# A change to a kernel

A Trainium2 kernel in raw Bass. Each change is traced through the code before it is run; then its result is given, and at the end why.

## The inputs

From the reference program:

~~~python
kernel_name = 'mk_gnn_ffn_d1_gnn_r16_01e7d6'
~~~

The reference program's inputs, by name, type and shape:

~~~text
x: float32 [625, 512]
src: int32 [10625]
dst: int32 [10625]
L0_gnn_eps: float32 []
L0_gnn_W1: float32 [512, 1024]
L0_gnn_b1: float32 [1024]
L0_gnn_g1: float32 [1024]
L0_gnn_be1: float32 [1024]
L0_gnn_W2: float32 [1024, 512]
L0_gnn_b2: float32 [512]
L0_gnn_g2: float32 [512]
L0_gnn_be2: float32 [512]
L0_ffn_Wr: float32 [512, 64]
L0_ffn_sWg: float32 [2, 512, 512]
L0_ffn_sWu: float32 [2, 512, 512]
L0_ffn_sWd: float32 [2, 512, 512]
L0_ffn_Wg: float32 [64, 512, 512]
L0_ffn_Wu: float32 [64, 512, 512]
L0_ffn_Wd: float32 [64, 512, 512]
~~~

## The kernel

This version passes the check below. Parts that the changes do not touch are left out, as marked.

~~~python
import concourse.bass as bass
from concourse import mybir
from contextlib import ExitStack
f32 = mybir.dt.float32
f32r = mybir.dt.float32r
bf16 = mybir.dt.bfloat16
i16 = mybir.dt.int16
i32 = mybir.dt.int32
u32 = mybir.dt.uint32
ALU = mybir.AluOpType
ACT = mybir.ActivationFunctionType
AX = mybir.AxisListType
def gnn_moe_kernel(nc, x_in, src_in, dst_in, eps_in, W1, b1, g1, be1, W2, b2, g2, be2,
                   Wr, sWg, sWu, sWd, Wg, Wu, Wd, out):
    N, D = x_in.shape
    NE = src_in.shape[0]
    H = W1.shape[1]
    E = Wg.shape[0]
    NS = sWg.shape[0]
    TOPK = 6
    EPS = 1e-5
    P = 125
    T = N // P
    C = NE // P
    assert N == T * P and NE == C * P and D == 512 and H == 2 * D and E == 64
    KD = D // 128
    KH = H // 128
    U = 11
    CP = -(-C // U) * U
    HALF = 314
    NP = 2 * HALF
    CAP = 88
    TILES = -(-N // CAP)
    ROWS = TILES * CAP
    DUMMY = N
    TAB = DUMMY + CAP
    MAXOV = 128
    NR = 9
    NSH = NS * T
    ITEM0 = 4 + 3 * NS
    ITEMS = ITEM0 + 3 * E
    ctx = ExitStack()
    with ctx:
        base = [-(-nc.sbuf_base // 64) * 64]
        def region(size):
            at = base[0]
            base[0] = at + -(-size // 64) * 64
            assert base[0] <= nc.sbuf_usable_end, base[0]
            return at
        class Region:
            def __init__(self, size):
                self.start, self.end = region(size), 0
                self.end = base[0]
                self.at = self.start
            def rewind(self):
                self.at = self.start
            def place(self, name, shape, dt):
                n = mybir.dt.size(dt)
                for s in shape[1:]:
                    n *= s
                t = nc.alloc_sbuf_tensor_at(name, shape, dt, offset=self.at)
                self.at += -(-n // 32) * 32
                assert self.at <= self.end, (name, self.at - self.end)
                return t
        rMisc = Region(11136)
# ... lines 66 to 71 left out
        rOh = Region(CP * N * 2)
# ... lines 73 to 79 left out
        before = m("before", [P, P], bf16)
# ... lines 81 to 92 left out
        after = m("after", [C, 1], f32)
# ... lines 94 to 96 left out
        blen = m("blen", [1, T], f32)
        brow_i = m("brow_i", [1, 3 * T], i32)
        dcol = m("dcol", [P, CP], f32)
        scol = m("scol", [P, CP], f32)
        st6 = m("st6", [128, T, 6], f32)
        mv = m("mv", [128, T, 2], f32)
        veps = m("veps", [128, T], f32)
        vroot = m("vroot", [128, T], f32)
        rstd = m("rstd", [128, T], f32)
        vtmp = m("vtmp", [128, T], f32)
        marks = m("marks", [1, T + 2], f32)
        bscale = m("bscale", [128, KH + KD], f32)
        bshift = m("bshift", [128, KH + KD], f32)
        ovrow = m("ovrow", [1, 2 * MAXOV + 1], i32)
        lidx = m("lidx", [CAP, 1], i32)
        gidx = [m(f"gidx{i}", [CAP, 1], i32) for i in range(2)]
        sidx = [m(f"sidx{i}", [CAP, 1], i32) for i in range(2)]
        wr_f = m("wr_f", [128, KD, E], f32)
        wr_hi = m("wr_hi", [128, KD, E], f32r)
        wr_lo = m("wr_lo", [128, KD, E], f32r)
        x_sb = rX.place("x_sb", [P, T, D], f32)
        h0 = rH0.place("h0", [P, T, D], f32)
        rH0.rewind()
        xn = rH0.place("xn", [P, T, D], f32)
        rH0.rewind()
        raw7 = rH0.place("raw7", [128, KD, 512], f32)
        aT = [rAT.place(f"aT{i}", [P, T, P], f32) for i in range(2)]
        ablk = rAT.place("ablk", [P, N], f32)
        rAT.rewind()
        raw8 = rAT.place("raw8", [128, KD, 512], f32)
        rAT.rewind()
        lpre = rAT.place("lpre", [E, ROWS, 2], f32)
        rAT.rewind()
        zb = rAT.place("zb", [128, 2, NP], f32)
        rAT.rewind()
        z2 = rAT.place("z2", [128, KD, NP], f32)
        rAT.rewind()
        ohk = rAT.place("ohk", [P, TOPK, T, E], bf16)
# ... lines 135 to 138 left out
        rHT.rewind()
        xnT_hi = rHT.place("xnT_hi", [128, KD, NP], f32r)
        xnT_lo = rHT.place("xnT_lo", [128, KD, NP], f32r)
        raw = [rRaw.place(f"raw{i}", [128, KD, 512], f32) for i in range(2)]
        win = rWin.place("win", [P, CP, P], bf16)
        rWin.rewind()
        r1_hi = rWin.place("r1_hi", [128, KH, NP], f32r)
        rWin.rewind()
        hs = [rWin.place(f"hs{i}", [128, D], f32) for i in range(2)]
        ysb = [rWin.place(f"ysb{i}", [CAP, D], f32) for i in range(2)]
        hTj_hi = rWin.place("hTj_hi", [128, KD, 128], f32r)
        hTj_lo = rWin.place("hTj_lo", [128, KD, 128], f32r)
        raw6 = rWin.place("raw6", [128, KD, 512], f32)
        oh = rOh.place("oh", [P, CP, N], bf16)
        rOh.rewind()
        raw += [rOh.place(f"raw{i}", [128, KD, 512], f32) for i in range(2, 6)]
        raw += [raw6, raw7, raw8]
        wt_hi = [rOh.place(f"wt_hi{i}", [128, KD, 512], f32r) for i in range(3)]
        wt_lo = [rOh.place(f"wt_lo{i}", [128, KD, 512], f32r) for i in range(3)]
        tail = rOh.at
        r1_lo = rOh.place("r1_lo", [128, KH, NP], f32r)
        rOh.at = tail
        xg = [rOh.place(f"xg{i}", [CAP, D], f32) for i in range(2)]
        xT_hi = [rOh.place(f"xT_hi{i}", [128, KD, CAP], f32r) for i in range(2)]
        xT_lo = [rOh.place(f"xT_lo{i}", [128, KD, CAP], f32r) for i in range(2)]
        lgT = rOh.place("lgT", [E, NP], f32)
        prob = rOh.place("prob", [P, T, E], f32)
        maskb = rOh.place("maskb", [P, T, E], bf16)
        slotv = rOh.place("slotv", [P, T, E], f32)
        top8 = rOh.place("top8", [P, T, 8], f32)
        top8i = rOh.place("top8i", [P, T, 8], u32)
        top8f = rOh.place("top8f", [P, T, 8], f32)
        psum1 = rOh.place("psum1", [P, 5, T], f32)
        dest = rOh.place("dest", [P, TOPK, T], f32)
        dest_i = rOh.place("dest_i", [P, TOPK * T], i32)
        pair = rOh.place("pair", [P, TOPK * T, 2], f32)
        extra = rOh.place("extra", [128, E], f32)
        incl = rOh.place("incl", [128, E], f32)
        one64 = rOh.place("one64", [128, E], f32)
        cmp64 = rOh.place("cmp64", [128, E], f32)
        prod64 = rOh.place("prod64", [128, E], f32)
        ocol = rOh.place("ocol", [128, 6], f32)
        idx_sb = rOh.place("idx_sb", [CAP, E], i32)
        gate_sb = rOh.place("gate_sb", [CAP, E], f32)
# ... lines 183 to 191 left out
        ps = ctx.enter_context(nc.psum_tensor("ps", [128, 8, 512], f32))
        x_tab = nc.dram_tensor("x_tab", [TAB, D], f32, kind="Internal").ap()
        out_tab = nc.dram_tensor("out_tab", [TAB, D], f32, kind="Internal").ap()
        slots = nc.dram_tensor("slots", [E * ROWS, 2], f32, kind="Internal").ap()
        def sem(name):
            return ctx.enter_context(nc.semaphore(name))
        s_edges, s_x, s_vec, s_eps, s_wr = (sem(n) for n in
                                            ("edges_in", "x_in", "vectors_in", "eps_in", "router_in"))
        s_raw = [sem(f"raw_in{i}") for i in range(NR)]
        s_pre = sem("prefilled")
        s_cst = sem("constants")
        s_v = sem("vector_step")
        s_a = sem("scalar_step")
        s_edgef, s_edgeT, s_bnd, s_bndT, s_bmx, s_bmxT, s_brow = (sem(n) for n in (
            "edges_float", "edges_T", "bounds", "bounds_T", "bounds_max", "bounds_row_T", "block_rows"))
        s_vecT, s_oh, s_win, s_adj, s_atc, s_at, s_h0 = (sem(n) for n in (
            "vectors_T", "onehot_src", "windows", "adjacency", "aT_copied", "aT_ready", "h0_ready"))
        s_ac, s_aT = sem("A_copied"), sem("A_transposed")
        s_agg, s_hhiT, s_hT = (sem(n) for n in ("aggregated", "hT_hi_ready", "hT_ready"))
        s_var, s_root = sem("variance"), sem("root")
        s_z, s_zc, s_sc, s_r, s_rhi, s_rlo = (sem(n) for n in (
            "z_product", "z_copied", "bn_scale", "relu_done", "relu_hi", "relu_lo"))
        s_h2T, s_x1 = sem("h2_T"), sem("x1_piece")
        s_xn, s_xnp, s_xnhi, s_xnlo = sem("xn_tile"), sem("xn_T"), sem("xnT_hi"), sem("xnT_lo")
        s_xtab, s_lgT, s_lgTc, s_lg = sem("x_tab_out"), sem("logits_T"), sem("logits_T_copied"), sem("logits")
        s_nmx, s_exp, s_mask, s_pos, s_dest = (sem(n) for n in ("neg_max", "exps", "mask", "positions", "dest"))
        s_sct, s_lst, s_lstT, s_idx = (sem(n) for n in ("slots_out", "slots_in", "slots_T", "index_ready"))
        s_ovc, s_ovT, s_ov = sem("extra_cols"), sem("extra_T"), sem("extra_ready")
        s_acc = sem("base_sum")
        s_hi, s_lo = sem("weights_hi"), sem("weights_lo")
        s_g, s_u, s_th, s_d, s_tx = (sem(n) for n in ("gate_product", "up_product", "h_T", "down_product", "x_T"))
        s_silu, s_mul, s_hhi, s_hlo, s_y = (sem(n) for n in ("silu_done", "h_done", "h_hi", "h_lo", "y_ready"))
        s_xg = [sem(f"x_gathered{i}") for i in range(2)]
        s_xhi, s_xlo = sem("x_hi"), sem("x_lo")
        s_col = sem("index_column")
        s_go = sem("indirect_let_through")
        s_tab, s_scat, s_lc, s_li, s_out = (sem(n) for n in (
            "out_tab_base", "y_added", "extra_slots_in", "extra_index", "out_done"))
        W1v = W1.rearrange("(k p) n -> p k n", p=128)
        W2v = W2.rearrange("(k p) n -> p k n", p=128)
        first = [W1v[:, :, 0:512], W1v[:, :, 512:1024], W2v[:, 0:KD, :], W2v[:, KD:KH, :]]
        for s in range(NS):
            first += [w[s].rearrange("(k p) n -> p k n", p=128) for w in (sWg, sWu, sWd)]
        experts = [w.rearrange("e (k p) n -> e p k n", p=128) for w in (Wg, Wu, Wd)]
        G_, U_, D_ = 1, 2, 0
        PAIRS = (E - 2) // 2
        SIX = 6
        ROUNDS = (E - 4) // SIX
        assert 3 * SIX % NR == 0 and SIX % 2 == 0 and ROUNDS * SIX == E - 4
        uses = [len([i for i in range(ITEMS) if i % NR == s]) for s in range(NR)]
        def item_of(r, j):
            return ITEM0 + 3 * j - 1 + r
        def slot_of(r, j):
            return item_of(r, j) % NR
        def count_of(r, j, i=None):
            first_round = 16 * (item_of(r, j) // NR + 1)
            return first_round if i is None else i * (16 * 3 * SIX // NR) + first_round
# ... lines 249 to 271 left out
            def load_step(j, c):
                for r in range(3):
                    slot = slot_of(r, c)
                    sp.wait_ge(s_lo, item_of(r, j) - NR + 1)
                    sp.dma_start(raw[slot][:], experts[r][j if r < 2 else j - 1]).then_inc(s_raw[slot], 16)
# ... lines 277 to 295 left out
        def _(pool):
# ... lines 297 to 321 left out
            g.memset(ones_b[:], 1.0).then_inc(s_cst, 1)
            pool.wait_ge(s_xn, T)
            g.dma_start(x_tab[0:N, :].rearrange("(t p) d -> p t d", p=P), xn[:]).then_inc(s_xtab, 16)
            pool.wait_ge(s_z, KH + KD)
# ... lines 326 to 339 left out
            def gather(j, h, copies):
                g.tensor_copy(gidx[h][:], idx_sb[:, bass.ds(j, 1)]).then_inc(s_col, 1)
                pool.wait_ge(s_col, copies)
                pool.sem_inc(s_go, 1)
                g.indirect_dma_start(out=xg[h][:], out_offset=None, in_=x_tab,
                                     in_offset=bass.IndirectOffsetOnAxis(ap=gidx[h][:].bitcast(u32), axis=0)
                                     ).then_inc(s_xg[h], 16)
            def scatter(j, h, copies):
                g.tensor_copy(sidx[h][:], idx_sb[:, bass.ds(j, 1)]).then_inc(s_col, 1)
                pool.wait_ge(s_col, copies)
                pool.wait_ge(s_y, j + (NSH + 1))
                if not isinstance(j, int) or j >= 1:
                    pool.wait_ge(s_scat, j * 16)
                pool.sem_inc(s_go, 1)
                g.indirect_dma_start(out=out_tab, out_offset=bass.IndirectOffsetOnAxis(ap=sidx[h][:].bitcast(u32), axis=0),
                                     in_=ysb[h][:], in_offset=None, compute_op=ALU.add).then_inc(s_scat, 16)
# ... lines 356 to 379 left out
            with pool.If(total > 0):
                with pool.Fori(0, total) as o:
                    at = pool.value_load(ovrow[0:1, bass.ds(o + MAXOV, 1)], min_val=0, max_val=E * ROWS - CAP)
                    g.dma_start(lcol[:], slots[bass.ds(at, CAP), :]).then_inc(s_lc, 16)
                    pool.wait_ge(s_li, o + 1)
                    pool.sem_inc(s_go, 1)
                    g.indirect_dma_start(out=xg[0][:], out_offset=None, in_=x_tab,
                                         in_offset=bass.IndirectOffsetOnAxis(ap=lidx[:, 0:1].bitcast(u32), axis=0)
                                         ).then_inc(s_xg[0], 16)
                    pool.wait_ge(s_y, o + (NSH + E + 1))
                    pool.sem_inc(s_go, 1)
                    g.indirect_dma_start(out=out_tab, out_offset=bass.IndirectOffsetOnAxis(ap=lidx[:, 0:1].bitcast(u32), axis=0),
                                         in_=ysb[0][:], in_offset=None, compute_op=ALU.add).then_inc(s_scat, 16)
                    pool.wait_ge(s_scat, o * 16 + 16 * (E + 1))
        @block.scalar
        def _(act):
            sc = nc.scalar
            at = 0
            for v, k in ((b1, KH), (g1, KH), (be1, KH), (b2, KD), (g2, KD), (be2, KD)):
                act.dma_start(vrows[at:at + k, :], v.rearrange("(k p) -> k p", p=128)).then_inc(s_vec, 16)
                at += k
            act.dma_start(eps_sb[:], eps_in).then_inc(s_eps, 16)
            act.dma_start(wr_f[:], Wr.rearrange("(k p) e -> p k e", p=128)).then_inc(s_wr, 16)
            act.wait_ge(s_wr, 16)
            sc.activation(wr_hi[:], wr_f[:], ACT.Copy).then_inc(s_hi, 1)
            def split_hi(slot, use, buf):
                act.wait_ge(s_raw[slot], use)
                sc.activation(wt_hi[buf][:], raw[slot][:], ACT.Copy).then_inc(s_hi, 1)
            def a_copy(b):
                act.wait_ge(s_adj, b + 1)
                if b == 0:
                    act.wait_ge(s_pre, 48)
                else:
                    act.wait_ge(s_aT, b)
                q = 2 * (b % 2)
                sc.activation(ablk[:, 0:4 * P], ps[0:P, q, 0:4 * P], ACT.Copy).then_inc(s_ac, 1)
                sc.activation(ablk[:, 4 * P:N], ps[0:P, q + 1, 0:P], ACT.Copy).then_inc(s_ac, 1)
            def at_copy(b):
                act.wait_ge(s_aT, b + 1)
                if b >= 2:
                    act.wait_ge(s_agg, b - 1)
                sc.activation(aT[b % 2][:, 0:4, :], ps[0:P, 4, 0:4 * P].rearrange("p (s n) -> p s n", s=4),
                              ACT.Copy).then_inc(s_atc, 1)
                sc.activation(aT[b % 2][:, 4, :], ps[0:P, 7, 0:P], ACT.Copy).then_inc(s_atc, 1)
            def agg_hi(b):
                act.wait_ge(s_agg, b + 1)
                sc.activation(hT_hi[:, :, b * P:(b + 1) * P],
                              ps[:, 5, 0:KD * P].rearrange("p (k n) -> p k n", k=KD), ACT.Copy).then_inc(s_hhiT, 1)
            a_copy(0)
            for b in range(1, T):
                a_copy(b)
                at_copy(b - 1)
                if b == 1:
                    act.wait_ge(s_var, 1)
                    sc.activation(vroot[0:P, :], veps[0:P, :], ACT.Sqrt).then_inc(s_root, 1)
                if b >= 2:
                    agg_hi(b - 2)
# ... lines 437 to 442 left out
            def z_copy(i, dst, bias):
                act.wait_ge(s_z, i + 1)
                q = 2 * (i % 2)
                sc.activation(dst.rearrange("p (h n) -> p h n", h=2), ps[:, q:q + 2, 0:HALF], ACT.Identity,
                              bias=vcols[:, bias:bias + 1]).then_inc(s_zc, 1)
            act.wait_ge(s_vecT, 2)
            act.wait_ge(s_at, T)
            act.wait_ge(s_agg, T)
            z_copy(0, zb[:, 0, :], 0)
            for f in range(KH):
                act.wait_ge(s_var, 2 + f)
                sc.activation(vroot[:, 0:1], veps[:, 0:1], ACT.Sqrt).then_inc(s_root, 1)
                if f + 1 < KH:
                    if f >= 1:
                        act.wait_ge(s_rlo, f)
                    z_copy(f + 1, zb[:, (f + 1) % 2, :], f + 1)
                act.wait_ge(s_sc, f + 1)
                sc.activation(zb[:, f % 2, :], zb[:, f % 2, :], ACT.Relu, bias=bshift[:, f:f + 1],
                              scale=bscale[:, f:f + 1]).then_inc(s_r, 1)
                act.wait_ge(s_r, f + 1)
                sc.activation(r1_hi[:, f, :], zb[:, f % 2, :], ACT.Copy).then_inc(s_rhi, 1)
                if f == 4:
                    act.wait_ge(s_z, 4)
                    split_hi(3, 16, 0)
            act.wait_ge(s_z, KH)
            split_hi(4, 16, G_)
            act.wait_ge(s_rlo, KH)
            z_copy(KH, z2[:, 0, :], 3 * KH)
            for d in range(KD):
                i = KH + d
                act.wait_ge(s_var, 2 + i)
                sc.activation(vroot[:, 0:1], veps[:, 0:1], ACT.Sqrt).then_inc(s_root, 1)
                if d + 1 < KD:
                    z_copy(i + 1, z2[:, d + 1, :], 3 * KH + d + 1)
                act.wait_ge(s_sc, i + 1)
                sc.activation(z2[:, d, :], z2[:, d, :], ACT.Relu, bias=bshift[:, i:i + 1],
                              scale=bscale[:, i:i + 1]).then_inc(s_r, 1)
            split_hi(5, 16, U_)
            split_hi(6, 16, D_)
            act.wait_ge(s_var, 2 + KH + KD)
            sc.activation(vroot[0:P, :], veps[0:P, :], ACT.Sqrt).then_inc(s_root, 1)
            for t in range(T):
                act.wait_ge(s_xnp, t + 1)
                sc.activation(xnT_hi[:, :, t * P:(t + 1) * P],
                              ps[:, t % 2, 0:KD * P].rearrange("p (k n) -> p k n", k=KD), ACT.Copy).then_inc(s_xnhi, 1)
            act.wait_ge(s_lgT, 1)
            sc.activation(lgT[:].rearrange("p (h n) -> p h n", h=2), ps[0:E, 2:4, 0:HALF], ACT.Copy).then_inc(s_lgTc, 1)
            act.wait_ge(s_nmx, 1)
            for t in range(T):
                sc.activation(prob[:, t, :], ps[0:P, 4, t * E:(t + 1) * E], ACT.Exp, bias=psum1[:, 0, t:t + 1],
                              accum_out=psum1[:, 1, t:t + 1]).then_inc(s_exp, 1)
            def silu(J, h, m_):
                act.wait_ge(s_g, J + 1)
                if not isinstance(J, int) or J >= 2:
                    act.wait_ge(s_th, J - 1)
                sc.activation(hs[h][0:m_, :], ps[0:m_, 0, :], ACT.Silu).then_inc(s_silu, 1)
            def h_hi(J, m_):
                act.wait_ge(s_th, J + 1)
                if not isinstance(J, int) or J >= 1:
                    act.wait_ge(s_d, J)
                sc.activation(hTj_hi[:, :, 0:m_], ps[:, 3, 0:KD * m_].rearrange("p (k n) -> p k n", k=KD),
                              ACT.Copy).then_inc(s_hhi, 1)
            for q in range(NSH):
                silu(q, q % 2, P)
                if q == T - 1:
# ... lines 508 to 521 left out
            def x_hi(j, h):
                act.wait_ge(s_tx, j + 1)
                if not isinstance(j, int) or j >= 2:
                    act.wait_ge(s_u, j + (NSH - 1))
                sc.activation(xT_hi[h][:], ps[:, 5, 0:KD * CAP].rearrange("p (k n) -> p k n", k=KD),
                              ACT.Copy).then_inc(s_xhi, 1)
            def y_copy(j, h, gate):
                act.wait_ge(s_d, j + (NSH + 1))
                if not isinstance(j, int) or j >= 2:
                    act.wait_ge(s_scat, j * 16 - 16)
                sc.activation(ysb[h][:], ps[0:CAP, 2, :], ACT.Copy, scale=gate).then_inc(s_y, 1)
            x_hi(0, 0)
            h_hi(NSH - 1, P)
            def step(j, c, i=None):
                J = j + NSH
# ... lines 537 to 562 left out
            with act.If(total > 0):
                with act.Fori(0, total) as o:
                    for r, buf in enumerate((G_, U_, D_)):
                        act.wait_ge(s_raw[r], o * 16 + 16 * (uses[r] + 1))
                        act.wait_ge(s_d, o + (NSH + E))
                        sc.activation(wt_hi[buf][:], raw[r][:], ACT.Copy).then_inc(s_hi, 1)
                    x_hi(o + E, 0)
                    silu(o + (NSH + E), 0, CAP)
# ... lines 571 to 574 left out
        def _(dve):
            v = nc.vector
            n_v = [0]
            def link(ins):
                n_v[0] += 1
                ins.then_inc(s_v, 1)
                dve.wait_ge(s_v, n_v[0])
# ... lines 582 to 589 left out
            v.tensor_reduce(cmin[:], dstf[:], axis=AX.X, op=ALU.min)
            link(v.tensor_reduce(cmax[:], dstf[:], axis=AX.X, op=ALU.max))
            dve.wait_ge(s_cst, 7)
            link(v.tensor_scalar(touch[:], blk_hi[0:C, :], cmin[:], None, ALU.is_gt))
# ... lines 594 to 601 left out
            def sources(a, b):
                for c in range(a, b):
                    v.tensor_scalar(oh[:, c, :], iota16[0:P, :], scol[:, c:c + 1], None, ALU.is_equal).then_inc(s_oh, 1)
            FIRST = 2
            sources(0, 9)
            dve.wait_ge(s_bndT, 1)
            v.tensor_reduce(bmax[:], ps[0:2 * T, 7, 0:C], axis=AX.X, op=ALU.max).then_inc(s_bmx, 1)
            sources(9, FIRST * U)
            dve.wait_ge(s_bmxT, 1)
            link(v.tensor_scalar(brow[:, 0:T], ps[0:1, 7, 128:128 + T], -1.0, float(C), ALU.mult, ALU.add))
            link(v.tensor_scalar(brow[:, 0:T], brow[:, 0:T], float(C - 1), None, ALU.min))
            link(v.tensor_tensor(blen[:], ps[0:1, 7, 128 + T:128 + 2 * T], brow[:, 0:T], ALU.subtract))
            link(v.tensor_tensor(cnt_cmp[:], blen[:].unsqueeze(2).broadcast_to([1, T, CP // U]),
                                 steps[:].unsqueeze(1).broadcast_to([1, T, CP // U]), ALU.is_gt))
            link(v.tensor_reduce(brow[:, T:2 * T], cnt_cmp[:], axis=AX.X, op=ALU.add))
            link(v.tensor_scalar(brow[:, T:2 * T], brow[:, T:2 * T], 1.0, None, ALU.max))
            link(v.tensor_scalar(blen[:], brow[:, T:2 * T], float(-U), float(CP), ALU.mult, ALU.add))
            link(v.tensor_tensor(brow[:, 0:T], brow[:, 0:T], blen[:], ALU.min))
# ... lines 620 to 623 left out
            link(v.tensor_reduce(brow[:, 2 * T:3 * T], cnt_cmp[:], axis=AX.X, op=ALU.add))
            link(v.tensor_scalar(brow[:, 2 * T:3 * T], brow[:, 2 * T:3 * T], float(FIRST), None, ALU.max))
            for b in range(2 * T + 1, 3 * T):
                link(v.tensor_tensor(brow[:, b:b + 1], brow[:, b:b + 1], brow[:, b - 1:b], ALU.max))
            v.tensor_copy(brow_i[:], brow[:]).then_inc(s_brow, 1)
            dve.wait_ge(s_brow, 1)
            def more_sources(b):
                made = FIRST if b == 0 else dve.value_load(brow_i[0:1, 2 * T + b - 1:2 * T + b],
                                                           min_val=FIRST, max_val=CP // U)
                want = dve.value_load(brow_i[0:1, 2 * T + b:2 * T + b + 1], min_val=FIRST, max_val=CP // U)
                with dve.If(want > made):
                    with dve.Fori(0, want - made) as i:
                        for u in range(U):
                            c = nc.s_assert_within((i + made) * U + u, u, CP - U + u,
                                                   skip_runtime_bounds_check_because="groups made <= CP / U")
                            v.tensor_scalar(oh[:, bass.ds(c, 1), :].rearrange("p a n -> p (a n)"), iota16[0:P, :],
                                            scol[:, bass.ds(c, 1)], None, ALU.is_equal).then_inc(s_oh, 1)
            def windows(b):
                lo = dve.value_load(brow_i[0:1, b:b + 1], min_val=0, max_val=C - 1)
                n = dve.value_load(brow_i[0:1, T + b:T + b + 1], min_val=1, max_val=CP // U)
                if b >= 1:
                    dve.wait_ge(s_adj, b)
                with dve.Fori(0, n) as i:
                    c = nc.s_assert_within(lo + i * U, 0, CP - U,
                                           skip_runtime_bounds_check_because="lo + U n <= CP")
                    v.tensor_tensor(win[:, bass.ds(i * U, U), :],
                                    iota16[0:P, b * P:(b + 1) * P].unsqueeze(1).broadcast_to([P, U, P]),
                                    dcol[:, bass.ds(c, U)].unsqueeze(2).broadcast_to([P, U, P]),
                                    ALU.is_equal).then_inc(s_win, 1)
            def newton(n, m_):
                link(v.reciprocal(rstd[0:m_, 0:n], vroot[0:m_, 0:n]))
                link(v.tensor_tensor(vtmp[0:m_, 0:n], rstd[0:m_, 0:n], rstd[0:m_, 0:n], ALU.mult))
                link(v.tensor_tensor(vtmp[0:m_, 0:n], vtmp[0:m_, 0:n], veps[0:m_, 0:n], ALU.mult))
                link(v.tensor_scalar(vtmp[0:m_, 0:n], vtmp[0:m_, 0:n], -0.5, 1.5, ALU.mult, ALU.add))
                link(v.tensor_tensor(rstd[0:m_, 0:n], rstd[0:m_, 0:n], vtmp[0:m_, 0:n], ALU.mult))
            def layernorm(dst, src, roots, done):
# ... lines 660 to 664 left out
                link(v.memset(marks[:, T:T + 1], 0.0))
                v.tensor_scalar(veps[0:P, :], mv[0:P, :, 1], EPS, None, ALU.add).then_inc(s_var, 1)
                dve.wait_ge(s_root, roots)
                newton(T, P)
                for t in range(T):
                    v.tensor_scalar(dst[:, t, :], src[:, t, :], mv[0:P, t, 0:1], rstd[0:P, t:t + 1],
                                    ALU.subtract, ALU.mult).then_inc(done, 1)
            windows(0)
            more_sources(0)
            more_sources(1)
            windows(1)
            more_sources(2)
            windows(2)
            dve.wait_ge(s_x, 16)
            layernorm(h0, x_sb, 1, s_h0)
            dve.wait_ge(s_vecT, 2)
            v.tensor_copy(vcols[:], ps[:, 6, 256:256 + 3 * (KH + KD)])
            link(v.tensor_scalar(eps1[:], ps[0:P, 6, 300:301], 1.0, None, ALU.add))
            dve.wait_ge(s_hi, 1)
            v.tensor_tensor(wr_lo[:], wr_f[:], wr_hi[:].bitcast(f32), ALU.subtract).then_inc(s_vecT, 1)
            def at_diag(b):
                dve.wait_ge(s_atc, 2 * b + 2)
                sl = aT[b % 2][:, b, :]
                v.scalar_tensor_tensor(sl, ident[0:P, 0:P], eps1[:], sl, ALU.mult, ALU.add).then_inc(s_at, 1)
            def agg_lo(b):
                dve.wait_ge(s_hhiT, b + 1)
                v.tensor_tensor(hT_lo[:, :, b * P:(b + 1) * P],
                                ps[:, 5, 0:KD * P].rearrange("p (k n) -> p k n", k=KD),
                                hT_hi[:, :, b * P:(b + 1) * P].bitcast(f32), ALU.subtract).then_inc(s_hT, 1)
            def split_lo(slot, i, buf):
                dve.wait_ge(s_hi, i + 2)
                v.tensor_tensor(wt_lo[buf][:], raw[slot][:], wt_hi[buf][:].bitcast(f32),
                                ALU.subtract).then_inc(s_lo, 1)
            dve.wait_ge(s_pre, 48)
            v.memset(hT_hi[:, :, N:NP].bitcast(f32), 0.0)
            v.memset(hT_lo[:, :, N:NP].bitcast(f32), 0.0)
            for b in range(2, T):
                if b >= 3:
                    more_sources(b)
                    windows(b)
                at_diag(b - 2)
                if b >= 3:
                    agg_lo(b - 3)
            v.tensor_tensor(x_sb[:], x_sb[:], h0[:], ALU.add).then_inc(s_v, 1)
            n_v[0] += 1
            at_diag(T - 2)
            agg_lo(T - 3)
            at_diag(T - 1)
            split_lo(0, 0, 0)
# ... lines 714 to 717 left out
            def bn_stats_of(z, i):
                dve.wait_ge(s_zc, i + 1)
                v.bn_stats(st6[:, 0, :], z[:, 0:HALF])
                link(v.bn_stats(st6[:, 1, :], z[:, HALF:N]))
                link(v.bn_aggr(mv[:, 0, :], st6[:, 0:2, :].rearrange("p a b -> p (a b)")))
                v.tensor_scalar(veps[:, 0:1], mv[:, 0, 1:2], EPS, None, ALU.add).then_inc(s_var, 1)
            def bn_scale(i, gam, bet):
                dve.wait_ge(s_root, i + 2)
                newton(1, 128)
                link(v.tensor_tensor(bscale[:, i:i + 1], rstd[:, 0:1], vcols[:, gam:gam + 1], ALU.mult))
                link(v.tensor_tensor(vtmp[:, 0:1], mv[:, 0, 0:1], bscale[:, i:i + 1], ALU.mult))
                v.tensor_tensor(bshift[:, i:i + 1], vcols[:, bet:bet + 1], vtmp[:, 0:1], ALU.subtract).then_inc(s_sc, 1)
            bn_stats_of(zb[:, 0, :], 0)
            for f in range(KH):
# ... lines 732 to 735 left out
                v.tensor_tensor(r1_lo[:, f, :], zb[:, f % 2, :], r1_hi[:, f, :].bitcast(f32),
                                ALU.subtract).then_inc(s_rlo, 1)
                if f == 4:
                    split_lo(3, 3, 0)
            split_lo(4, 4, G_)
            def x1_piece(d):
                q = 4 + 2 * (d % 2)
                dve.wait_ge(s_h2T, d + 1)
                v.tensor_tensor(x_sb[:, 0:4, d * 128:(d + 1) * 128], x_sb[:, 0:4, d * 128:(d + 1) * 128],
                                ps[0:P, q, :].rearrange("p (t n) -> p t n", t=4), ALU.add)
                v.tensor_tensor(x_sb[:, 4, d * 128:(d + 1) * 128], x_sb[:, 4, d * 128:(d + 1) * 128],
                                ps[0:P, q + 1, 0:128], ALU.add).then_inc(s_x1, 1)
# ... lines 748 to 755 left out
            dve.wait_ge(s_x1, KD)
            layernorm(xn, x_sb, 2 + KH + KD, s_xn)
            split_lo(5, 5, U_)
            v.memset(xnT_hi[:, :, N:NP].bitcast(f32), 0.0)
            v.memset(xnT_lo[:, :, N:NP].bitcast(f32), 0.0)
            for t in range(T):
                dve.wait_ge(s_xnhi, t + 1)
                v.tensor_tensor(xnT_lo[:, :, t * P:(t + 1) * P],
                                ps[:, t % 2, 0:KD * P].rearrange("p (k n) -> p k n", k=KD),
                                xnT_hi[:, :, t * P:(t + 1) * P].bitcast(f32), ALU.subtract).then_inc(s_xnlo, 1)
            dve.wait_ge(s_xn, T)
            v.tensor_tensor(x_sb[:], x_sb[:], xn[:], ALU.add).then_inc(s_acc, 1)
            split_lo(6, 6, D_)
            dve.wait_ge(s_lg, 1)
            link(v.tensor_reduce(psum1[:, 2, :], ps[0:P, 4, 0:T * E].rearrange("p (t e) -> p t e", t=T),
                                 axis=AX.X, op=ALU.max))
            v.tensor_scalar(psum1[:, 0, :], psum1[:, 2, :], -1.0, None, ALU.mult).then_inc(s_nmx, 1)
            def route_top():
# ... lines 774 to 776 left out
                for t in range(T):
                    v.max(top8[:, t, :], prob[:, t, :])
                link(v.memset(marks[:, T:T + 1], 0.0))
                for t in range(T):
# ... lines 781 to 787 left out
            def route_mask():
                dve.wait_ge(s_cst, 16)
                link(v.tensor_tensor(ohk[:], iota64[0:P, :].unsqueeze(1).unsqueeze(1).broadcast_to([P, TOPK, T, E]),
                                     top8f[:, :, 0:TOPK].rearrange("p t k -> p k t").unsqueeze(3)
                                     .broadcast_to([P, TOPK, T, E]), ALU.is_equal))
                with nc.allow_low_precision(reason="sums of zeros and at most a single one"):
                    v.tensor_reduce(maskb[:], ohk[:].rearrange("p k t e -> p t e k"), axis=AX.X,
                                    op=ALU.add).then_inc(s_mask, 1)
            def route_dest():
                dve.wait_ge(s_pos, 1)
                link(v.tensor_tensor(slotv[:], ps[0:P, 6, 0:T * E].rearrange("p (t e) -> p t e", t=T),
                                     rowoff[0:P, :].unsqueeze(1).broadcast_to([P, T, E]), ALU.add))
                for k in range(TOPK):
                    v.tensor_tensor(prod[:, k, :, :], ohk[:, k, :, :], slotv[:], ALU.mult)
                link(v.memset(marks[:, T:T + 1], 0.0))
                link(v.tensor_reduce(dest[:], prod[:], axis=AX.X, op=ALU.add))
                v.tensor_copy(dest_i[:], dest[:].rearrange("p k t -> p (k t)")).then_inc(s_dest, 1)
# ... lines 805 to 820 left out
            def route_rows():
                dve.wait_ge(s_ovT, 1)
                v.tensor_copy(ovrow[:, 0:2 * MAXOV], ps[0:1, 4, 0:2 * MAXOV])
                link(v.tensor_copy(ovrow[:, 2 * MAXOV:2 * MAXOV + 1], incl[0:1, E - 1:E]))
                v.memset(marks[:, T + 1:T + 2], 0.0).then_inc(s_ov, 1)
            def route_index():
                dve.wait_ge(s_lstT, 1)
                link(v.tensor_copy(gate_sb[:], ps[0:CAP, 4, E:2 * E]))
                v.tensor_copy(idx_sb[:], ps[0:CAP, 4, 0:E]).then_inc(s_idx, 1)
            def mult(J, h, m_):
                dve.wait_ge(s_silu, J + 1)
                dve.wait_ge(s_u, J + 1)
                v.tensor_tensor(hs[h][0:m_, :], hs[h][0:m_, :], ps[0:m_, 1, :], ALU.mult).then_inc(s_mul, 1)
            def h_lo(J, m_):
                dve.wait_ge(s_hhi, J + 1)
                v.tensor_tensor(hTj_lo[:, :, 0:m_], ps[:, 3, 0:KD * m_].rearrange("p (k n) -> p k n", k=KD),
                                hTj_hi[:, :, 0:m_].bitcast(f32), ALU.subtract).then_inc(s_hlo, 1)
            def y_add(q):
                dve.wait_ge(s_d, q + 1)
                if q == 0:
                    dve.wait_ge(s_acc, 1)
                if q >= T:
                    dve.wait_ge(s_y, q - T + 1)
                v.tensor_tensor(x_sb[:, q % T, :], x_sb[:, q % T, :], ps[0:P, 2, :], ALU.add).then_inc(s_y, 1)
# ... lines 845 to 861 left out
            def x_lo(j, h):
                dve.wait_ge(s_xhi, j + 1)
                v.tensor_tensor(xT_lo[h][:], ps[:, 5, 0:KD * CAP].rearrange("p (k n) -> p k n", k=KD),
                                xT_hi[h][:].bitcast(f32), ALU.subtract).then_inc(s_xlo, 1)
            x_lo(0, 0)
            split_lo((ITEM0 + 1) % NR, ITEM0 + 1, U_)
            h_lo(NSH - 1, P)
            y_add(NSH - 1)
            def step(j, c):
                J = j + NSH
# ... lines 872 to 902 left out
        def _(pe):
# ... lines 904 to 906 left out
            t_.transpose(ps[0:P, 6, 0:C], dstf[:], ident[0:C, 0:C])
            t_.transpose(ps[0:P, 6, C:2 * C], srcf[:], ident[0:C, 0:C]).then_inc(s_edgeT, 1)
            pe.wait_ge(s_bnd, 2)
            t_.transpose(ps[0:2 * T, 7, 0:C], bounds[:], ident[0:C, 0:C]).then_inc(s_bndT, 1)
            pe.wait_ge(s_bmx, 1)
            t_.transpose(ps[0:1, 7, 128:128 + 2 * T], bmax[:], ident[0:2 * T, 0:2 * T]).then_inc(s_bmxT, 1)
            NV = 3 * (KH + KD)
            pe.wait_ge(s_vec, 96)
            pe.wait_ge(s_eps, 16)
            pe.wait_ge(s_oh, 1)
            t_.transpose(ps[:, 6, 256:256 + NV], vrows[:], ident[0:NV, 0:NV]).then_inc(s_vecT, 1)
            t_.matmul(ps[0:P, 6, 300:301], ones_row[:], eps_sb[:], start=True, stop=True).then_inc(s_vecT, 1)
            pe.wait_ge(s_brow, 1)
            before_b = [0]
            def adjacency(b):
# ... lines 922 to 930 left out
                for o, c0, c1 in outs:
                    t_.matmul(o, zero_b[:], oh[:, 0, c0:c1], start=True, stop=False)
                with pe.Fori(0, n) as i:
                    pe.wait_ge(s_win, i + before_b[0] + 1)
                    for u in range(U):
                        c = nc.s_assert_within(lo + i * U + u, u, CP - U + u,
                                               skip_runtime_bounds_check_because="lo + U n <= CP")
                        for o, c0, c1 in outs:
                            t_.matmul(o, win[:, i * U + u, :], oh[:, c, c0:c1], start=False, stop=False)
                for o, c0, c1 in outs:
                    last = t_.matmul(o, zero_b[:], oh[:, 0, c0:c1], start=False, stop=True)
                last.then_inc(s_adj, 1)
                before_b[0] = before_b[0] + n
            def a_transpose(b):
                pe.wait_ge(s_ac, 2 * b + 2)
                if b >= 1:
                    pe.wait_ge(s_atc, 2 * b)
                for s in range(T):
                    o = ps[0:P, 4, s * P:(s + 1) * P] if s < 4 else ps[0:P, 7, 0:P]
                    last = t_.transpose(o, ablk[:, s * P:(s + 1) * P], ident[0:P, 0:P])
                last.then_inc(s_aT, 1)
            def aggregate(b):
                pe.wait_ge(s_at, b + 1)
                pe.wait_ge(s_h0, T)
                if b >= 1:
                    pe.wait_ge(s_hT, b)
                for d in range(KD):
                    for s in range(T):
                        last = t_.matmul(ps[:, 5, d * P:(d + 1) * P], h0[:, s, d * 128:(d + 1) * 128],
                                         aT[b % 2][:, s, :], start=(s == 0), stop=(s == T - 1))
                last.then_inc(s_agg, 1)
            for b in range(T):
                adjacency(b)
# ... lines 964 to 969 left out
            aggregate(T - 1)
            def split_product(outs, terms, relu=False):
                n = len(terms)
                for k, (ah, al, bh, bl) in enumerate(terms):
                    if relu:
                        pe.wait_ge(s_rlo, k + 1)
                        if k == KD:
                            pe.wait_ge(s_lo, 4)
                    for p_, (a, b) in enumerate(((ah, bh), (ah, bl), (al, bh))):
                        for o, r in zip(outs, b):
                            last = t_.matmul(o, a, r, start=(k == 0 and p_ == 0), stop=(k == n - 1 and p_ == 2))
                return last
            def halves(t, k):
                return [t[:, k, 0:HALF], t[:, k, HALF:NP]]
            for f in range(KH):
                buf = f // 4
# ... lines 986 to 991 left out
                col = (f % 4) * 128
                split_product([ps[:, q, 0:HALF], ps[:, q + 1, 0:HALF]],
                              [(wt_hi[buf][:, k, col:col + 128], wt_lo[buf][:, k, col:col + 128],
                                halves(hT_hi, k), halves(hT_lo, k)) for k in range(KD)]).then_inc(s_z, 1)
            def h2_transpose(d):
                q = 4 + 2 * (d % 2)
                pe.wait_ge(s_r, KH + d + 1)
                if d >= 2:
                    pe.wait_ge(s_x1, d - 1)
                for t in range(T):
                    last = t_.transpose(ps[0:P, q + t // 4, (t % 4) * 128:(t % 4 + 1) * 128],
                                        z2[:, d, t * P:(t + 1) * P], ident[:])
                last.then_inc(s_h2T, 1)
            for d in range(KD):
                i = KH + d
                if d == 0:
                    pe.wait_ge(s_lo, 3)
                pe.wait_ge(s_zc, i - 1)
                q = 2 * (i % 2)
                col = d * 128
                split_product([ps[:, q, 0:HALF], ps[:, q + 1, 0:HALF]],
                              [(wt_hi[2 if k < KD else 0][:, k % KD, col:col + 128],
                                wt_lo[2 if k < KD else 0][:, k % KD, col:col + 128],
                                halves(r1_hi, k), halves(r1_lo, k)) for k in range(KH)],
                              relu=(d == 0)).then_inc(s_z, 1)
                if d >= 1:
                    h2_transpose(d - 1)
            h2_transpose(KD - 1)
            pe.wait_ge(s_zc, KH + KD)
            for t in range(T):
                pe.wait_ge(s_xn, t + 1)
                if t >= 2:
                    pe.wait_ge(s_xnlo, t - 1)
                for k in range(KD):
                    last = t_.transpose(ps[:, t % 2, k * P:(k + 1) * P], xn[:, t, k * 128:(k + 1) * 128],
                                        ident[0:P, 0:P])
                last.then_inc(s_xnp, 1)
            pe.wait_ge(s_xnlo, T)
            pe.wait_ge(s_x1, KD)
            pe.wait_ge(s_vecT, 3)
            split_product([ps[0:E, 2, 0:HALF], ps[0:E, 3, 0:HALF]],
                          [(wr_hi[:, k, :], wr_lo[:, k, :], halves(xnT_hi, k), halves(xnT_lo, k))
                           for k in range(KD)]).then_inc(s_lgT, 1)
            pe.wait_ge(s_lgTc, 1)
            for t in range(T):
                last = t_.transpose(ps[0:P, 4, t * E:(t + 1) * E], lgT[:, t * P:(t + 1) * P], ident[0:E, 0:E])
            last.then_inc(s_lg, 1)
            def product(bank, m_, lhi, llo, buf, done):
                split_product([ps[0:m_, bank, :]],
                              [(lhi(k), llo(k), [wt_hi[buf][:, k, :]], [wt_lo[buf][:, k, :]])
                               for k in range(KD)]).then_inc(done, 1)
            def gate(J, m_, lhi, llo):
                if not isinstance(J, int) or J >= 1:
                    pe.wait_ge(s_silu, J)
                product(0, m_, lhi, llo, G_, s_g)
            def up(J, m_, lhi, llo):
                if not isinstance(J, int) or J >= 1:
                    pe.wait_ge(s_mul, J)
                product(1, m_, lhi, llo, U_, s_u)
            def h_transpose(J, h, m_):
                pe.wait_ge(s_mul, J + 1)
                if not isinstance(J, int) or J >= 1:
                    pe.wait_ge(s_hlo, J)
                for k in range(KD):
                    last = t_.transpose(ps[:, 3, k * m_:(k + 1) * m_], hs[h][0:m_, k * 128:(k + 1) * 128],
                                        ident[0:m_, 0:m_])
                last.then_inc(s_th, 1)
            def down(J, m_):
                pe.wait_ge(s_hlo, J + 1)
                if not isinstance(J, int) or J >= 1:
                    pe.wait_ge(s_y, J)
                product(2, m_, lambda k: hTj_hi[:, k, 0:m_], lambda k: hTj_lo[:, k, 0:m_], D_, s_d)
            def positions():
                pe.wait_ge(s_mask, 1)
                for t in range(T):
                    for s in range(t + 1):
                        last = t_.matmul(ps[0:P, 6, t * E:(t + 1) * E], before[:] if s == t else ones_b[:, 0:P],
                                         maskb[:, s, :], start=(s == 0), stop=(s == t))
                for s in range(T):
                    last = t_.matmul(ps[:, 7, 0:E], ones_b[:], maskb[:, s, :], start=(s == 0), stop=(s == T - 1))
                last.then_inc(s_pos, 1)
            def extra_rows():
                pe.wait_ge(s_ovc, 1)
                pe.wait_ge(s_exp, T)
                for r in range(2):
                    last = t_.transpose(ps[0:1, 4, r * MAXOV:(r + 1) * MAXOV], ocol[:, r:r + 1], ident[:])
                last.then_inc(s_ovT, 1)
            def list_columns():
                pe.wait_ge(s_lst, 16)
                pe.wait_ge(s_ov, 1)
                for r in range(2):
                    last = t_.transpose(ps[0:CAP, 4, r * E:(r + 1) * E], ltile[:, :, r], ident[0:E, 0:E])
                last.then_inc(s_lstT, 1)
            def x_transpose(j, h, use):
                pe.wait_ge(s_xg[h], use)
                if not isinstance(j, int) or j >= 1:
                    pe.wait_ge(s_xlo, j)
                for k in range(KD):
                    last = t_.transpose(ps[:, 5, k * CAP:(k + 1) * CAP], xg[h][:, k * 128:(k + 1) * 128],
                                        ident[0:CAP, 0:CAP])
                last.then_inc(s_tx, 1)
            for q in range(NSH):
                n0 = (q % T) * P
                lhi = lambda k: xnT_hi[:, k, n0:n0 + P]
                llo = lambda k: xnT_lo[:, k, n0:n0 + P]
                if q == 0:
                    pe.wait_ge(s_lo, 5)
                if q == T:
                    pe.wait_ge(s_lo, 8)
                gate(q, P, lhi, llo)
                if q >= 1:
                    h_transpose(q - 1, (q - 1) % 2, P)
                if q == 0:
                    pe.wait_ge(s_lo, 6)
                if q == T:
                    pe.wait_ge(s_lo, 9)
                up(q, P, lhi, llo)
                if q >= 1:
                    if q == 1:
                        pe.wait_ge(s_lo, 7)
                    if q == T + 1:
                        pe.wait_ge(s_lo, 10)
                    down(q - 1, P)
                if q == 1:
                    positions()
# ... lines 1117 to 1123 left out
            def step(j, h, hn, xuse, first_=False, last_=False):
                J = j + NSH
# ... lines 1126 to 1169 left out
_INS = ['x', 'src', 'dst', 'L0_gnn_eps', 'L0_gnn_W1', 'L0_gnn_b1', 'L0_gnn_g1', 'L0_gnn_be1', 'L0_gnn_W2',
        'L0_gnn_b2', 'L0_gnn_g2', 'L0_gnn_be2', 'L0_ffn_Wr', 'L0_ffn_sWg', 'L0_ffn_sWu', 'L0_ffn_sWd',
        'L0_ffn_Wg', 'L0_ffn_Wu', 'L0_ffn_Wd']
def kernel(**inputs):
# ... lines 1174 to 1179 left out
    for name in _INS:
# ... lines 1181 to 1184 left out
        args.append(nc.dram_tensor(f"in_{name}", a.shape, _mybir.dt.from_np(a.dtype), kind="ExternalInput").ap())
    n, d = inputs['x'].shape
    args.append(nc.dram_tensor("out_0", (n, d), _mybir.dt.float32, kind="ExternalOutput").ap())
# ... lines 1188 to 1191 left out
~~~

## The check

Each version is built for the chip and then run in the instruction-level simulator with its race detector on. The run must end, and the outputs must be finite and agree with the reference within bounds. A version can fail by a data race, a semaphore race, a deadlock, NaN or inf, wrong values, a read of memory that it has not written, or a refusal by the build. The simulator fills memory that was never written with NaN and refuses most reads of bytes that still belong to an earlier tile.

## Change 1, to the kernel above

~~~diff
--- before.py
+++ after.py
@@ -28,6 +28,7 @@
     U = 11
     CP = -(-C // U) * U
     HALF = 314
+    LG = (313, 312)
     NP = 2 * HALF
     CAP = 88
     TILES = -(-N // CAP)
@@ -112,8 +113,6 @@
         gidx = [m(f"gidx{i}", [CAP, 1], i32) for i in range(2)]
         sidx = [m(f"sidx{i}", [CAP, 1], i32) for i in range(2)]
         wr_f = m("wr_f", [128, KD, E], f32)
-        wr_hi = m("wr_hi", [128, KD, E], f32r)
-        wr_lo = m("wr_lo", [128, KD, E], f32r)
         x_sb = rX.place("x_sb", [P, T, D], f32)
         h0 = rH0.place("h0", [P, T, D], f32)
         rH0.rewind()
@@ -158,9 +157,13 @@
         tail = rOh.at
         r1_lo = rOh.place("r1_lo", [128, KH, NP], f32r)
         rOh.at = tail
+        xnT_f = rOh.place("xnT_f", [128, KD, N], f32)
+        past = rOh.at
+        rOh.at = tail
         xg = [rOh.place(f"xg{i}", [CAP, D], f32) for i in range(2)]
         xT_hi = [rOh.place(f"xT_hi{i}", [128, KD, CAP], f32r) for i in range(2)]
         xT_lo = [rOh.place(f"xT_lo{i}", [128, KD, CAP], f32r) for i in range(2)]
+        rOh.at = max(rOh.at, past)
         lgT = rOh.place("lgT", [E, NP], f32)
         prob = rOh.place("prob", [P, T, E], f32)
         maskb = rOh.place("maskb", [P, T, E], bf16)
@@ -212,7 +215,7 @@
         s_z, s_zc, s_sc, s_r, s_rhi, s_rlo = (sem(n) for n in (
             "z_product", "z_copied", "bn_scale", "relu_done", "relu_hi", "relu_lo"))
         s_h2T, s_x1 = sem("h2_T"), sem("x1_piece")
-        s_xn, s_xnp, s_xnhi, s_xnlo = sem("xn_tile"), sem("xn_T"), sem("xnT_hi"), sem("xnT_lo")
+        s_xnf, s_xn, s_xnp, s_xnhi, s_xnlo = sem("xnT_copied"), sem("xn_tile"), sem("xn_T"), sem("xnT_hi"), sem("xnT_lo")
         s_xtab, s_lgT, s_lgTc, s_lg = sem("x_tab_out"), sem("logits_T"), sem("logits_T_copied"), sem("logits")
         s_nmx, s_exp, s_mask, s_pos, s_dest = (sem(n) for n in ("neg_max", "exps", "mask", "positions", "dest"))
         s_sct, s_lst, s_lstT, s_idx = (sem(n) for n in ("slots_out", "slots_in", "slots_T", "index_ready"))
@@ -400,8 +403,6 @@
                 at += k
             act.dma_start(eps_sb[:], eps_in).then_inc(s_eps, 16)
             act.dma_start(wr_f[:], Wr.rearrange("(k p) e -> p k e", p=128)).then_inc(s_wr, 16)
-            act.wait_ge(s_wr, 16)
-            sc.activation(wr_hi[:], wr_f[:], ACT.Copy).then_inc(s_hi, 1)
             def split_hi(slot, use, buf):
                 act.wait_ge(s_raw[slot], use)
                 sc.activation(wt_hi[buf][:], raw[slot][:], ACT.Copy).then_inc(s_hi, 1)
@@ -483,10 +484,14 @@
             sc.activation(vroot[0:P, :], veps[0:P, :], ACT.Sqrt).then_inc(s_root, 1)
             for t in range(T):
                 act.wait_ge(s_xnp, t + 1)
+                sc.activation(xnT_f[:, :, t * P:(t + 1) * P],
+                              ps[:, t % 2, 0:KD * P].rearrange("p (k n) -> p k n", k=KD), ACT.Copy).then_inc(s_xnf, 1)
                 sc.activation(xnT_hi[:, :, t * P:(t + 1) * P],
                               ps[:, t % 2, 0:KD * P].rearrange("p (k n) -> p k n", k=KD), ACT.Copy).then_inc(s_xnhi, 1)
             act.wait_ge(s_lgT, 1)
-            sc.activation(lgT[:].rearrange("p (h n) -> p h n", h=2), ps[0:E, 2:4, 0:HALF], ACT.Copy).then_inc(s_lgTc, 1)
+            for h in range(2):
+                sc.activation(lgT[:, h * LG[0]:h * LG[0] + LG[h]], ps[h * E:(h + 1) * E, 2 + h, 0:LG[h]],
+                              ACT.Copy).then_inc(s_lgTc, 1)
             act.wait_ge(s_nmx, 1)
             for t in range(T):
                 sc.activation(prob[:, t, :], ps[0:P, 4, t * E:(t + 1) * E], ACT.Exp, bias=psum1[:, 0, t:t + 1],
@@ -680,8 +685,6 @@
             dve.wait_ge(s_vecT, 2)
             v.tensor_copy(vcols[:], ps[:, 6, 256:256 + 3 * (KH + KD)])
             link(v.tensor_scalar(eps1[:], ps[0:P, 6, 300:301], 1.0, None, ALU.add))
-            dve.wait_ge(s_hi, 1)
-            v.tensor_tensor(wr_lo[:], wr_f[:], wr_hi[:].bitcast(f32), ALU.subtract).then_inc(s_vecT, 1)
             def at_diag(b):
                 dve.wait_ge(s_atc, 2 * b + 2)
                 sl = aT[b % 2][:, b, :]
@@ -692,7 +695,7 @@
                                 ps[:, 5, 0:KD * P].rearrange("p (k n) -> p k n", k=KD),
                                 hT_hi[:, :, b * P:(b + 1) * P].bitcast(f32), ALU.subtract).then_inc(s_hT, 1)
             def split_lo(slot, i, buf):
-                dve.wait_ge(s_hi, i + 2)
+                dve.wait_ge(s_hi, i + 1)
                 v.tensor_tensor(wt_lo[buf][:], raw[slot][:], wt_hi[buf][:].bitcast(f32),
                                 ALU.subtract).then_inc(s_lo, 1)
             dve.wait_ge(s_pre, 48)
@@ -1021,18 +1024,21 @@
             for t in range(T):
                 pe.wait_ge(s_xn, t + 1)
                 if t >= 2:
+                    pe.wait_ge(s_xnf, t - 1)
                     pe.wait_ge(s_xnlo, t - 1)
                 for k in range(KD):
                     last = t_.transpose(ps[:, t % 2, k * P:(k + 1) * P], xn[:, t, k * 128:(k + 1) * 128],
                                         ident[0:P, 0:P])
                 last.then_inc(s_xnp, 1)
-            pe.wait_ge(s_xnlo, T)
+            pe.wait_ge(s_xnf, T)
             pe.wait_ge(s_x1, KD)
-            pe.wait_ge(s_vecT, 3)
-            split_product([ps[0:E, 2, 0:HALF], ps[0:E, 3, 0:HALF]],
-                          [(wr_hi[:, k, :], wr_lo[:, k, :], halves(xnT_hi, k), halves(xnT_lo, k))
-                           for k in range(KD)]).then_inc(s_lgT, 1)
-            pe.wait_ge(s_lgTc, 1)
+            pe.wait_ge(s_wr, 16)
+            for k in range(KD):
+                for h in range(2):
+                    last = t_.matmul(ps[h * E:(h + 1) * E, 2 + h, 0:LG[h]], wr_f[:, k, :],
+                                     xnT_f[:, k, h * LG[0]:h * LG[0] + LG[h]], start=(k == 0), stop=(k == KD - 1))
+            last.then_inc(s_lgT, 1)
+            pe.wait_ge(s_lgTc, 2)
             for t in range(T):
                 last = t_.transpose(ps[0:P, 4, t * E:(t + 1) * E], lgT[:, t * P:(t + 1) * P], ident[0:E, 0:E])
             last.then_inc(s_lg, 1)
~~~

### Trace

1. Hunks in order.
 - `LG = (313, 312)`: a new pair of column counts, summing to 625 = N.
 - `wr_hi`, `wr_lo` are removed from the misc region.
 - `xnT_f` [128, 4, 625] f32 is placed at `tail` in `rOh`, over `r1_lo`, `xg`, `xT_hi`, `xT_lo`; `rOh.at` becomes a maximum.
 - Semaphore `s_xnf` is new.
 - Scalar: the router split and its wait on `s_wr` go, and with them one `s_hi` increment. An extra copy per tile goes from bank t%2 to `xnT_f`. The logits copy becomes two, from bank 2 partitions 0-63 and bank 3 partitions 64-127.
 - Vector: the `wr_lo` subtraction and `dve.wait_ge(s_hi, 1)` go; `split_lo` waits for i + 1.
 - Tensor: the transposes also wait on `s_xnf`; `s_xnlo, T` becomes `s_xnf, T`; `s_vecT, 3` becomes `s_wr, 16`; the router product is plain fp32; `s_lgTc` is awaited at 2.

2. Does `LG` cover `lgT`? h = 0 writes columns 0..312, h = 1 writes 313..624. The transposes read `lgT[:, t * P:(t + 1) * P]`, the last being 500..624. Columns 625..627 are never read there. Every byte read is written.

3. Space. `xnT_f` takes 10000 bytes, placed as 10016. The old tenants take 4096 + 2816 + 2816 = 9728, so later tiles move up by 288 bytes. Lines 183-191 are left out, so the total cannot be formed; growth is small.

4. Does `xnT_f` overwrite live `r1_lo`? Its first write follows `act.wait_ge(s_xnp, t + 1)`. The tensor engine issues that transpose after the last z product that reads `r1_lo`, and after `pe.wait_ge(s_zc, KH + KD)`, which needs that product complete. The `r1_lo` writes were collected by `act.wait_ge(s_rlo, KH)`. On the other side, `xT_hi` is written after `s_tx`, and `x_transpose` sits behind the logits product on the tensor queue. `xg` is gathered through `idx_sb`, which comes from the logits by way of `s_lstT`. The overlay holds, as far as the printed lines go.

5. `s_hi` counting. Formerly the router copy was the first increment, so item i finished at i + 2. Now item 0 finishes at 1 and item i at i + 1, and `dve.wait_ge(s_hi, i + 1)` agrees: item 4 waits for 5, item 6 for 7. Parts of `step` are left out and may hold other waits on `s_hi`; no guess is made.

6. `s_vecT`. The third increment and its only printed wait vanish together. The remaining waits ask for 2, supplied by `t_.transpose(...).then_inc(s_vecT, 1)` and the eps matmul. `wr_f` is now read by the tensor engine directly, and `pe.wait_ge(s_wr, 16)` orders it behind its DMA.

7. Router product legality. Operands are f32 with K = 128 partitions, M = 64, N = 313 or 312. Output h = 0 is bank 2 partitions 0-63; h = 1 is bank 3 partitions 64-127. The Trainium skill's PSUM page gives one bank per matmul and a `first_mm` zero region of that bank on the quadrants written, so the two interleaved groups do not clear each other. The start partition 64 is a valid column tile. The last earlier readers of banks 2 and 3 are the z copies, closed by `s_zc` at 12. The scalar copies read partitions 64-127 and write partitions 0-63 of `lgT`; the Trainium skill does not say that this shift is refused.

8. Transpose loop, banks t%2. t = 0 and t = 1 write banks 0 and 1 with no new wait. At t = 2 bank 0 is reused: waits are `s_xnf` ≥ 1 and `s_xnlo` ≥ 1, the latter following `s_xnhi` ≥ 1, so all three readers of tile 0 are done. At t = 4: `s_xnf` ≥ 3 and `s_xnlo` ≥ 3, covering tile 2. Within the loop each reuse is ordered.

9. After the loop: what did `pe.wait_ge(s_xnlo, T)` cover besides the router product? Tile 3 is in bank 1 and tile 4 in bank 0, and their last readers are the vector subtractions `ps[:, t % 2, 0:KD * P]` into `xnT_lo`. The tensor engine has now seen `s_xnlo` only up to 3, that is tiles 0, 1, 2. The question is whether anything else orders tiles 3 and 4 before the next tensor write to banks 0 and 1.

10. Next tensor writes. After `s_lg` the loop begins at q = 0: `pe.wait_ge(s_lo, 5)`, then `gate(0, ...)`, for which J = 0 skips the `s_silu` wait, and `product(0, ...)` writes bank 0, partitions 0-124.
 - `s_lo` = 5 comes from `split_lo(4, 4, G_)`, issued on the vector engine before `x1_piece` and `layernorm(xn, ...)`, well before the `xnT_lo` loop.
 - `s_xnf` at 5 and `s_lgTc` at 2 are scalar increments. They cover the scalar reads, `xnT_hi` of tile 4 included, since it is issued before the logits copies. The scalar engine waits for `s_xnp` and `s_lgT` there and for nothing from the vector engine after the subtractions.
 - `s_x1` and `s_xn` precede the loop too.
 So the tile 4 read of bank 0 by the vector engine and the write of bank 0 by `gate(0)` have no order between them.

11. Bank 1 likewise: `up(0)` waits for `s_lo` 6, from `split_lo(5, 5, U_)`, which stands just before the memsets and the `xnT_lo` loop. For J = 0 there is no `s_mul` wait. The tile 3 read of bank 1 is not ordered with that write either. The first increment behind the loop that the tensor engine sees is `s_mul` 1 or `s_lo` 7, both at q = 1 after `gate(1)` begins.

12. Could the SBUF side of the removed wait also fail? `gate(0)` and `up(0)` read tile 0 of `xnT_lo`, `gate(1)` tile 1, both below `s_xnlo` 3; tile 3 is read at q = 3, after `s_lo` 7 has been awaited, which is issued behind the whole loop on the vector queue. That side stays ordered. Only the PSUM reuse is open.

13. Severity. In time, tile 4's subtraction may well end before the router product and the five transposes do, so values could come out right. But no semaphore says so, and the PSUM page counts a TensorE write against a VectorE access of one bank and quadrant as a collision. With the race detector on, an unordered write after read in bank 0 is what it looks for.

14. Weighing. Counts, overlay, column split and operand forms close; hidden `s_hi` waits and the partition shift are lesser doubts. The removed `s_xnlo, T` leaves banks 0 and 1 unprotected from `gate(0)` and `up(0)`. The forecast is a data race in PSUM, reported first at bank 0.

Verdict before the run: it fails with a data race (chance of passing: 8 in 100).

### Result

The version failed with a data race.

~~~text
PsumBankConflict: PSUM bank conflict (core 0): PE WRITE(ps) and the earlier DVE READ(ps) both use PSUM bank 0, partitions 0-31, and nothing orders them: the earlier instruction is DVE instruction #367 and engine PE is only synchronized with DVE instructions through #365.
Prior Instruction I-2966 : DVE TensorTensor wait:S[xnT_hi]>=5 out=[dt.float32r@xnT_lo_109_set+500:[[2512, 128], [628, 4], [1, 125]]] in=[dt.float32@ps_set:[[4096, 128], [1, 500]], dt.float32@xnT_hi_108_set+500:[[2512, 128], [628, 4], [1, 125]]] op=AluOpType.subtract  update:S[xnT_lo]++1
Current Instruction I-5589 :  PE Matmult wait:S[weights_lo]>=5 out=[dt.float32@ps_set:[[4096, 125], [1, 512]]] in=[dt.float32r@wt_hi1_127_set:[[2048, 128], [1, 512]], dt.float32r@xnT_hi_108_set:[[2512, 128], [1, 125]]] start_tensor_calc=True stop_tensor_calc=False tile_size=(128, 128) tile_position=(0, 0) 
~~~

## Trying a fix

Steps 10 and 11 found this fault. DVE #367 is tile 4's `xnT_lo` subtraction; PE is ordered only through #365, tile 2's, and `gate(0)` writes bank 0. The repair needs `s_xnlo` at `T` before `gate(0)`, which also covers bank 1 for `up(0)`.

~~~diff
--- before.py
+++ after.py
@@ -1102,4 +1102,5 @@
                 llo = lambda k: xnT_lo[:, k, n0:n0 + P]
                 if q == 0:
+                    pe.wait_ge(s_xnlo, T)
                     pe.wait_ge(s_lo, 5)
                 if q == T:
~~~

The wait collects all five subtractions before `gate(0)` and, by queue order, before `up(0)`, while the router product still waits only for `s_xnf`. No cycle arises: the subtractions need only `s_xnhi`, whose copies need transposes already issued. No space or count changes. The remaining risk is a later fault that the first stop hid, such as an `s_hi` or `s_xnlo` count in left-out step lines, or router values; the printed waits agree, so passing is likely. Chance of passing: 86 in 100.

The patched version passed the check.

The run confirms that the added wait orders the vector read that the message named before the tensor write; the patched version was not run on a chip. It cures the fault and keeps the change, giving up only the unordered start of `gate(0)`. "the router product still waits only for `s_xnf`" leaves out its waits for `s_x1` and `s_wr`; what holds is that it does not wait for `s_xnlo` at `T`. "the subtractions need only `s_xnhi`" is too narrow: `split_lo(5, 5, U_)`, ahead on the vector queue, waits for `s_hi` 6. Still no cycle arises.

## Why change 1 failed

The rule comes from the message and the Trainium skill's PSUM page: engines must be kept apart by bank and quadrant, and the chip does not stall but raises `PSUM_COLLISION`. Before the change, `pe.wait_ge(s_xnlo, T)` kept them apart in banks 0 and 1, besides ordering the router product's operands. A chip is exposed if the two accesses overlap; whether they would, with the router product and transposes between, is not run.

The trace in hindsight. The forecast was right; steps 9 and 10 decided it.

Step 11 is false in "The first increment behind the loop that the tensor engine sees is `s_mul` 1 or `s_lo` 7, both at q = 1 after `gate(1)` begins". `gate(1)` starts with `pe.wait_ge(s_silu, J)`, and the scalar engine issues `silu(0)` behind `act.wait_ge(s_nmx, 1)`, a vector increment that follows the whole `xnT_lo` loop. So `s_silu` 1 already orders the tensor engine behind the loop, before `gate(1)` writes. `gate(0)` and `up(0)` come earlier, so the finding stands.

The first run stopped at bank 0 and did not report bank 1 with `up(0)`; in the patched version the same wait closes it. The passing run settles, for the simulator and these inputs, the doubts of steps 3, 5 and 7 on left-out lines and the partition shift.

To carry over. When a wait is removed or its semaphore swapped because one consumer no longer needs the data, list every later access that the old wait had also ordered, and find what still orders each. In PSUM that includes any access by another engine to the same bank and quadrant; in SBUF it includes any access that conflicts over the same bytes.
